# A change to a kernel

A Trainium2 kernel in raw Bass. Each change is traced through the code before it is run; then its result is given, and at the end why.

## The inputs

From the reference program:

~~~python
kernel_name = 'mk_flamingo_gated_d1_seqx_r4_4e4fe0'
~~~

The reference program's inputs, by name, type and shape:

~~~text
x: float32 [2, 1024, 256]
ctx_768: float32 [2, 64, 192]
g_xattn: float32 [1]
g_ffn: float32 [1]
L0_xattn_g_x: float32 [256]
L0_xattn_b_x: float32 [256]
L0_xattn_g_c: float32 [192]
L0_xattn_b_c: float32 [192]
L0_xattn_Wq: float32 [256, 1024]
L0_xattn_Wk: float32 [192, 1024]
L0_xattn_Wv: float32 [192, 1024]
L0_xattn_Wo: float32 [1024, 256]
L0_ffn_router_w: float32 [256, 8]
L0_ffn_router_b: float32 [8]
L0_ffn_w1: float32 [8, 256, 512]
L0_ffn_b1: float32 [8, 512]
L0_ffn_w2: float32 [8, 512, 256]
L0_ffn_b2: float32 [8, 256]
L0_ffn_sw1: float32 [2, 256, 512]
L0_ffn_sb1: float32 [2, 512]
L0_ffn_sw2: float32 [2, 512, 256]
L0_ffn_sb2: float32 [2, 256]
~~~

## The kernel

This version passes the check below. Parts that the changes do not touch are left out, as marked.

~~~python
import numpy as np
import concourse.bass as bass
from concourse import mybir
from contextlib import ExitStack
F32 = mybir.dt.float32
F32R = mybir.dt.float32r
I32 = mybir.dt.int32
U32 = mybir.dt.uint32
ALU = mybir.AluOpType
ACT = mybir.ActivationFunctionType
AX = mybir.AxisListType
P = 128
BATCH, SEQ, D = 2, 1024, 256
TOK = BATCH * SEQ
NT = TOK // P
TPB = SEQ // P
KD = D // P
# ... lines 18 to 21 left out
E, S, HID = 8, 2, 512
HC = HID // P
SHC = S * HC
TOPK = 2
SLOT_TILES = TOK * TOPK // P + E - 1
SLOTS = SLOT_TILES * P
SUB = 256
TPS = SUB // P
NSUB = TOK // SUB
# ... lines 31 to 39 left out
ROW = D + 1
GROUP_OUT = 4
COPIES = 3
GAP = 32
def build(nc, x, ctx, g_xattn, g_ffn, g_x, b_x, g_c, b_c, Wq, Wk, Wv, Wo,
          router_w, router_b, w1, b1, w2, b2, sw1, sb1, sw2, sb2, out):
    st = ExitStack()
    with st:
        def sb(name, shape, dt=F32):
            return st.enter_context(nc.sbuf_tensor(name, shape, dt))
# ... lines 50 to 53 left out
        x_slot = nc.dram_tensor("x_slot", [SLOTS, ROW], F32, kind="Internal").ap()
        y_tok = nc.dram_tensor("y_tok", [TOPK * TOK + SLOTS, D], F32, kind="Internal").ap()
        HT_WORDS, W_WORDS, SW_WORDS = SHC * SUB, E * HC * D, S * KD * HID
        AT_X = 0
        AT_COLS = AT_X + NT * D
        AT_Y = AT_COLS + 2 * KD * SUB
        AT_YT = AT_Y + NT * ROW
        AT_W = AT_YT + KD * TOK
# ... lines 62 to 68 left out
        sb("mapped", [P, END])
# ... lines 70 to 73 left out
        xs_all = at_words("xs_all", [P, NT, D], AT_X)
# ... lines 75 to 78 left out
        VW = split("VW", [P, BATCH, NPAIR, D], AT_W + 2 * A_WORDS, AT_W + 3 * A_WORDS)
        w1_raw = at_words("w1_raw", [P, E, KD, HID], AT_W)
        w1_s = split("w1", [P, E, KD, HID], AT_W + W_WORDS, AT_W)
        w2_raw = at_words("w2_raw", [P, E, HC, D], AT_W2)
        w2_s = split("w2", [P, E, HC, D], AT_COLS, AT_W2)
# ... lines 84 to 90 left out
        wo_sb = at_words("wo_sb", [P, NPAIR, D], AT_YT + KD * INNER)
# ... lines 92 to 102 left out
        (Eb0, Eb1, half_sum, zbuf, xn_raw, xn_hi, xn_lo, pt_hi, pt_lo, ybuf, yTb, vbd), scratch = row_of(AT_STEP, [
            ("Eb0", [P, H, CTX], F32), ("Eb1", [P, H, CTX], F32), ("half_sum", [P, H, CTX // 2], F32),
            ("zbuf", [P, 2, D], F32), ("xn_raw", [P, 2, KD, P], F32), ("xn_hi", [P, 2, KD, P], F32R),
            ("xn_lo", [P, 2, KD, P], F32R), ("pt_hi", [P, NPAIR, P], F32R), ("pt_lo", [P, NPAIR, P], F32R),
            ("ybuf", [P, 2, D], F32), ("yTb", [P, 2, KD, P], F32), ("vbd", [P, NPAIR, BATCH, P], F32)])
# ... lines 108 to 110 left out
        (zero_row, vec_rows, cvec_rows, b2_rows, st1, ones, before, iota_e_i, iota_tile_i, iota_slot_i, iota_e, iota_tile, iota_slot,
         oh, chosen, run_t0, run_t1, run_e0, run_e1, full_tile, tiles_e, start_e, tot, place, picked, pos_f, passed,
         emap_f, dif, ex, den), end = row_of(scratch, [
             ("zero_row", [P, ROW], F32), ("vec_rows", [NVEC, P], F32), ("cvec_rows", [NCVEC, CK], F32), ("b2_rows", [COPIES * GAP, D], F32),
             ("st1", [P, NT, 6], F32), ("ones", [P, P], F32),
             ("before", [P, P], F32),
             ("iota_e_i", [P, E], I32), ("iota_tile_i", [P, NT], I32), ("iota_slot_i", [P, SLOT_TILES], I32),
             ("iota_e", [P, E], F32), ("iota_tile", [P, NT], F32), ("iota_slot", [P, SLOT_TILES], F32),
             ("oh", [P, TOPK, NT, E], F32), ("chosen", [P, NT, E], F32),
# ... lines 120 to 122 left out
             ("tot", [P, NT, E], F32), ("place", [P, NT, E], F32), ("picked", [P, TOPK, NT, E], F32),
             ("pos_f", [P, TOPK, NT], F32), ("passed", [P, SLOT_TILES, E - 1], F32), ("emap_f", [P, SLOT_TILES], F32),
# ... lines 125 to 129 left out
            return (split(name + "_cols", [P, TPS, KD, P], cols_at, cols_at + KD * SUB),
                    at_words(name + "_stage", [P, 2, 2, SUB], stage_at),
                    split(name + "_hT", [P, SHC, SUB], stage_at + 4 * SUB, stage_at + 4 * SUB + HT_WORDS))
        early = shared_buffers("early", AT_COLS, AT_STEP)
        late = shared_buffers("late", AT_W + W_WORDS, AT_W + W_WORDS + 2 * KD * SUB)
        y_got = at_words("y_got", [P, TOPK, NT, D], AT_W)
        assert TOPK * NT * D <= W_WORDS and 2 * KD * SUB + 4 * SUB + 2 * HT_WORDS <= W_WORDS
        (xsl, xsT_hi, xsT_lo, hs, hr, hr_hi, hr_lo, ysl), end = row_of(AT_STEP, [
            ("xsl", [P, 2, ROW], F32), ("xsT_hi", [P, KD, P], F32R), ("xsT_lo", [P, KD, P], F32R),
            ("hs", [P, HID], F32), ("hr", [P, HC, P], F32), ("hr_hi", [P, 2, HC, P], F32R),
            ("hr_lo", [P, 2, HC, P], F32R), ("ysl", [P, 2, D], F32)])
        assert end <= AT_W2 and 2 * ROW <= 4 * SUB
        ident = sb("ident", [P, P])
        vec_col, cvec_col = sb("vec_col", [P, NVEC]), sb("cvec_col", [CK, NCVEC])
        sb1_col = vec_col[:, 0:SHC]
        gx_col, bx_col = (vec_col[:, SHC + i * KD:SHC + (i + 1) * KD] for i in range(2))
        gc_col, bc_col = (cvec_col[:, i * KC:(i + 1) * KC] for i in range(2))
        b1_col = vec_col[:, NVEC - E * HC:]
        b1_cur = sb("b1_cur", [P, 2, HC])
        rw_sb = sb("rw_sb", [P, KD, E])
        rb_bc = sb("rb_bc", [P, E])
        bias_rows = sb("bias_rows", [COPIES * GAP, D], F32R)
        gate = sb("gate", [P, 2])
# ... lines 153 to 159 stand in the diff
        stc, mvc, vec, rc = sb("stc", [P, 6]), sb("mvc", [P, 2]), sb("vec", [P, 1]), sb("rc", [P, 1])
        st2, mv2, ve2, r2 = sb("st2", [P, 2, 6]), sb("mv2", [P, 2, 2]), sb("ve2", [P, 2]), sb("r2", [P, 2])
        mx, sm, rinv = sb("mx", [P, 2, H]), sb("sm", [P, 2, H]), sb("rinv", [P, 2, H])
        lg = sb("lg", [P, 2, E])
        v8, i8 = sb("v8", [P, 2, 8]), sb("i8", [P, 2, 8], U32)
        val = sb("val", [P, NT, TOPK])
        idx = sb("idx", [P, NT, TOPK])
        pos = sb("pos", [P, TOPK, NT], I32)
        emap = sb("emap", [P, SLOT_TILES], I32)
        dest = sb("dest", [P, SLOT_TILES], I32)
        spare = sb("spare", [P, SLOT_TILES], I32)
        prob = sb("prob", [P, TOPK, NT])
        wgt = sb("wgt", [P, TOPK, NT])
        comb = sb("comb", [P, NT, BIAS_ROWS])
        comb_cur = sb("comb_cur", [P, TPS, COPIES * GAP])
        bias_w = sb("bias_w", [COPIES * GAP, SUB], F32R)
        ld_ctx, ld_cvec, ld_k, ld_v, ld_q, ld_o, ld_small, ld_gate, ld_b2 = (
            sem(n) for n in ("ld_ctx", "ld_cvec", "ld_k", "ld_v", "ld_q", "ld_o", "ld_small", "ld_gate", "ld_b2"))
        NX = 4
        ld_x = [sem(f"ld_x{i}") for i in range(NX)]
        ld_sw, ld_w1, ld_w2 = (sem(n) for n in ("ld_sw", "ld_w1", "ld_w2"))
        consts, consts_a, counters, zeros_ready, zero_filled, rows_zeroed, b2_hi, b2_ready = (
            sem(n) for n in ("consts", "consts_a", "counters", "zeros_ready", "zero_filled", "rows_zeroed", "b2_hi",
# ... lines 183 to 185 left out
        kv_zeroed, cvec_psum, cvec_ready, vec_psum, vec_ready, kv_psum, kv_ready, wqt_psum, wqt_ready = (
            sem(n) for n in ("kv_zeroed", "cvec_psum", "cvec_ready", "vec_psum", "vec_ready", "kv_psum", "kv_ready", "wqt_psum", "wqt_ready"))
        fold_psum, fold_hi, fold_lo, vw_psum, vw_hi, vw_lo = (
            sem(n) for n in ("fold_psum", "fold_hi", "fold_lo", "vw_psum", "vw_hi", "vw_lo"))
        st1_ready, mv1_ready, r1_step, r1_ready, tg_ready, htg_ready = (
            sem(n) for n in ("st1_ready", "mv1_ready", "r1_step", "r1_ready", "tg_ready", "htg_ready"))
# ... lines 192 to 205 left out
        cols_hi, cols_ready, comb_ready, ct_psum, bias_hi, cur_ready, sh_psum, sh_raw, sh_hi, sh_lo, acc_psum, acc_free = (
            sem(n) for n in ("cols_hi", "cols_ready", "comb_ready", "ct_psum", "bias_hi", "cur_ready", "sh_psum", "sh_raw",
                             "sh_hi", "sh_lo", "acc_psum", "acc_free"))
        second_choice, scattered = sem("second_choice"), sem("scattered")
        xsl_loaded = [sem(f"xsl_loaded{i}") for i in range(2)]
        xt_psum, xt_hi, xt_lo, b1_ready, h_psum, h_ready, ht_psum, ht_raw, ht_hi, ht_lo, ye_psum, ye_ready = (
            sem(n) for n in ("xt_psum", "xt_hi", "xt_lo", "b1_ready", "h_psum", "h_ready", "ht_psum", "ht_raw", "ht_hi",
                             "ht_lo", "ye_psum", "ye_ready"))
        y_stored = [sem(f"y_stored{i}") for i in range(2)]
        y_loaded = [sem(f"y_loaded{i}") for i in range(NT // GROUP_OUT)]
        bias_psum, bias_added = sem("bias_psum"), sem("bias_added")
        first_added, both_added, out_ready, out_stored = (
            sem(n) for n in ("first_added", "both_added", "out_ready", "out_stored"))
        x_rows = x.rearrange("b (t p) d -> p (b t) d", p=P)
        out_rows = out.rearrange("b (t p) d -> p (b t) d", p=P)
        x_slot_tiles = x_slot.rearrange("(s p) d -> s p d", p=P)
        y_tok_tiles = y_tok[0:TOPK * TOK, :].rearrange("(k t p) d -> p k t d", k=TOPK, p=P)
        block = st.enter_context(nc.Block())
        def at(t):
            return bass.ds(t, 1)
        def peeled(t):
            return isinstance(t, int)
# ... lines 228 to 234 stand in the diff
                if i in before:
                    before[i]()
                step(i, i % 2, lambda t: 0 <= t < NT, i)
            with eng.Fori(0, (LOOP1 - LOOP0) // 2) as j:
                for par in range(2):
                    step(LOOP0 + par + j * 2, par, lambda t: True, None)
            for i in range(LOOP1, STEPS.stop):
                if i in before:
                    before[i]()
                step(i, i % 2, lambda t: 0 <= t < NT, i)
        SW_PIECE = 2 * SW_WORDS // 8
        SW_STEPS = {-2: (0, 1), -1: (2, 3), 0: (4,), 1: (5,), 2: (6,), 3: (7,)}
        SPLIT_W1 = 2
        W1_PER = E // (EARLY - SPLIT_W1)
        LATER = (0, 1)
        HALVES = (range(0, PAIRS // 2), range(PAIRS // 2, PAIRS))
        def turn_of(c):
            return c - len(LATER) if not peeled(c) else EARLY - 1 - len(LATER) + c if c in LATER else c
        def shared_early(eng, step, biases):
            with eng.Fori(SPLIT_W1, EARLY - 1) as c:
                step(c, early, more=True)
            for c in LATER:
                biases(c)
            step(EARLY - 1, early, more=False)
        ROUTED0 = 5
        ROUTED1 = SLOT_TILES - 2
        UNROLL = 4
        assert (ROUTED1 - ROUTED0) % UNROLL == 0
        def routed(eng, step):
            for s in range(ROUTED0):
                step(s, s % 2)
            with eng.Fori(0, (ROUTED1 - ROUTED0) // UNROLL) as j:
                for u in range(UNROLL):
                    step(j * UNROLL + (u + ROUTED0), (u + ROUTED0) % 2)
            for s in range(ROUTED1, SLOT_TILES):
                step(s, s % 2)
# ... lines 271 to 273 left out
        def _(sp):
# ... lines 275 to 287 left out
            sp.dma_start(gate[:, 0:1], g_xattn.partition_broadcast(P)).then_inc(ld_gate, 16)
            sp.dma_start(gate[:, 1:2], g_ffn.partition_broadcast(P)).then_inc(ld_gate, 16)
# ... lines 290 to 295 left out
            sp.wait_ge(zeros_ready, 2)
            sp.dma_start(x_slot_tiles.rearrange("s p d -> p s d"),
                         zero_row[:, :].unsqueeze(1).broadcast_to([P, SLOT_TILES, ROW])).then_inc(zero_filled, 16)
# ... lines 299 to 304 left out
            sp.wait_ge(scattered, 16 * TOPK * NT)
# ... lines 306 to 312 left out
            with sp.Fori(0, (SLOT_TILES - 3) // 2) as j:
                for u in range(2):
                    load(j * 2 + (u + 2), u)
            load(SLOT_TILES - 1, (SLOT_TILES - 1) % 2)
            sp.wait_ge(ye_psum, SLOT_TILES)
            sp.wait_ge(y_stored[0], 16 * ((SLOT_TILES + 1) // 2))
            sp.wait_ge(y_stored[1], 16 * (SLOT_TILES // 2))
            for g in range(NT // GROUP_OUT):
                tiles = slice(g * GROUP_OUT, (g + 1) * GROUP_OUT)
                for k in range(TOPK):
                    sp.dma_start(y_got[:, k, tiles, :], y_tok_tiles[:, k, tiles, :]).then_inc(y_loaded[g], 16)
            with sp.Fori(0, NT // TPS) as t:
                sp.wait_ge(out_ready, t * TPS + TPS)
                tiles = bass.ds(t * TPS, TPS)
                sp.dma_start(out_rows[:, tiles, :], xs_all[:, tiles, :]).then_inc(out_stored, 16)
            sp.wait_ge(out_stored, 16 * NT // TPS)
        @block.gpsimd
        def _(pool):
            nc.gpsimd.memset(minus_half[:, :], -0.5).then_inc(consts_a, 1)
            nc.gpsimd.memset(eps_col[:, :], EPS).then_inc(consts_a, 1)
            nc.gpsimd.memset(ones[:, :], 1.0).then_inc(consts_a, 1)
            pool.wait_ge(consts_a, 3)
            nc.gpsimd.affine_select(out=ident[:, :], in_=ones[:, :], compare_op=ALU.is_equal, fill=0.0, base=0,
                                    pattern=[[-1, P]], channel_multiplier=1).then_inc(consts, 1)
            nc.gpsimd.affine_select(out=before[:, :], in_=ones[:, :], compare_op=ALU.is_gt, fill=0.0, base=0,
                                    pattern=[[1, P]], channel_multiplier=-1).then_inc(consts, 1)
            nc.gpsimd.memset(kbd[:, :, :, :], 0.0).then_inc(kv_zeroed, 1)
            pool.wait_ge(cmv_ready, 1)
            nc.gpsimd.tensor_scalar(vec[:, :], mvc[:, 1:2], EPS, None, ALU.add).then_inc(cve_ready, 1)
# ... lines 342 to 347 stand in the diff
                pool.wait_ge(mv1_ready, end)
                nc.gpsimd.tensor_scalar(ve1[:, g], mv1[:, g, 1], EPS, None, ALU.add).then_inc(r1_step, 1)
                pool.wait_ge(r1_step, n + 1)
                nc.gpsimd.tensor_tensor(ra[:, g], ve1[:, g], minus_half[:, g], ALU.pow).then_inc(r1_step, 1)
                pool.wait_ge(r1_step, n + 2)
                nc.gpsimd.tensor_tensor(rq[:, g], ra[:, g], ra[:, g], ALU.mult).then_inc(r1_step, 1)
                pool.wait_ge(r1_step, n + 3)
                nc.gpsimd.tensor_tensor(rq[:, g], rq[:, g], mv1[:, g, 1], ALU.mult).then_inc(r1_step, 1)
                pool.wait_ge(r1_step, n + 4)
                nc.gpsimd.tensor_scalar(rq[:, g], rq[:, g], EPS, None, ALU.add).then_inc(r1_step, 1)
                pool.wait_ge(r1_step, n + 5)
# ... lines 359 to 379 stand in the diff
            def step(i, par, has, fixed):
                q = 1 - par
                if has(i + 1):
                    pool.wait_ge(exp_ready, i + 2)
                    if fixed is None or i >= 0:
                        pool.wait_ge(sum_ready, i + 1)
                    nc.gpsimd.tensor_tensor(half_sum[:, :, :], Eb[q][:, :, 0:CTX // 2], Eb[q][:, :, CTX // 2:], ALU.add
                                            ).then_inc(half_ready, 1)
                if has(i - 1):
                    pool.wait_ge(mv2_ready, i)
                    nc.gpsimd.tensor_tensor(ve2[:, q:q + 1], mv2[:, q, 1:2], eps_col[:, :], ALU.add).then_inc(ve2_ready, 1)
                    pool.wait_ge(ve2_ready, i)
                    nc.gpsimd.tensor_tensor(r2[:, q:q + 1], ve2[:, q:q + 1], minus_half[:, 0:1], ALU.pow
                                            ).then_inc(r2_ready, 1)
                if has(i + 1):
                    pool.wait_ge(rcp_ready, i + 2)
                    for g in range(2):
                        heads = slice(g * H // 2, (g + 1) * H // 2)
                        nc.gpsimd.tensor_tensor(Eb[q][:, heads, :], Eb[q][:, heads, :],
                                                rinv[:, q, heads].unsqueeze(2).broadcast_to([P, H // 2, CTX]), ALU.mult
                                                ).then_inc(p_ready, 1)
                if has(i + 3):
                    pool.wait_ge(xn_hi_ready, i + 4)
                    nc.gpsimd.tensor_tensor(xn_lo[:, q, :, :], xn_raw[:, q, :, :], xn_hi[:, q, :, :].bitcast(F32),
                                            ALU.subtract).then_inc(xn_ready, 1)
                if fixed in SW_STEPS:
                    for n in SW_STEPS[fixed]:
                        piece = slice(n * SW_PIECE, (n + 1) * SW_PIECE)
                        pool.wait_ge(sw_hi_ready, n + 1)
                        nc.gpsimd.tensor_tensor(sw_s[1][:, piece], sw_raw[:, piece], sw_s[0][:, piece].bitcast(F32),
                                                ALU.subtract).then_inc(sw_ready, 1)
            (cols_h, cols_l), stage, (hT_h, hT_l) = early
            def columns_rest(c):
# ... lines 413 to 419 stand in the diff
                    pair = slice(2 * j, 2 * j + 2)
                    nc.gpsimd.tensor_tensor(hT_l[:, pair, :], stage[:, j % 2, :, :], hT_h[:, pair, :].bitcast(F32),
                                            ALU.subtract).then_inc(sh_lo, 1)
                columns_rest(c + 1)
            pool.wait_ge(pos_ready, 1)
            pool.wait_ge(y_kept, NT)
            pool.wait_ge(zero_filled, 16)
            for k in range(TOPK):
                if k:
                    pool.wait_ge(scattered, 16 * NT)
                    name_rows(k)
                pool.wait_ge(second_choice, k + 1)
                for t in range(NT):
                    nc.gpsimd.indirect_dma_start(x_slot, bass.IndirectOffsetOnAxis(ap=pos[:, k, t:t + 1], axis=0),
                                                 y_all[:, t, :], None).then_inc(scattered, 16)
            for e in range(1, E, 2):
                pool.wait_ge(w2_hi_ready, e + 1)
                nc.gpsimd.tensor_tensor(w2_s[1][:, e, :, :], w2_raw[:, e, :, :], w2_s[0][:, e, :, :].bitcast(F32),
                                        ALU.subtract).then_inc(w2_pool, 1)
            for s in range(SLOT_TILES):
                pool.wait_ge(ye_ready, s + 1)
                nc.gpsimd.indirect_dma_start(y_tok, bass.IndirectOffsetOnAxis(ap=dest[:, s:s + 1], axis=0),
                                             ysl[:, s % 2, :], None).then_inc(y_stored[s % 2], 16)
        @block.scalar
# ... lines 444 to 449 stand in the diff
                act.dma_start(vec_rows[at_row:at_row + n, :], v).then_inc(ld_small, 16)
                at_row += n
            act.wait_ge(cvec_psum, 1)
            act.wait_ge(cnt_psum, 1)
            nc.scalar.activation(cvec_col[:, :], bank[0][0:CK, 2 * P:2 * P + NCVEC], ACT.Copy).then_inc(cvec_ready, 1)
            act.wait_ge(cvec_ready, 1)
            for k in range(KC):
                nc.scalar.activation(cnT[0:CK, k, :], bank[0][0:CK, k * P:(k + 1) * P], ACT.Identity,
                                     bias=bc_col[:, k:k + 1], scale=gc_col[:, k:k + 1]).then_inc(cnt_ready, 1)
            def blocks(dst, n, src, scale):
                act.wait_ge(kv_psum, n + 1)
                g = n % 2
                src = src[:, :].rearrange("p (c b j) -> p c b j", c=NPAIR // 2, b=BATCH)
                for a in range(2):
                    rows = slice(a * DH, (a + 1) * DH)
                    nc.scalar.activation(dst[rows, g * 4:(g + 1) * 4, :, a * CTX:(a + 1) * CTX], src[rows],
                                         ACT.Copy, scale=float(scale)).then_inc(kv_ready, 1)
            act.wait_ge(kv_zeroed, 2)
            for n in range(2):
                blocks(kbd, n, bank[1 + n], SCALE)
# ... lines 470 to 477 stand in the diff
                    k, c = n // 4, (n % 4) * 2
                    nc.scalar.activation(A[0][:, :, k, c * P:(c + 2) * P].rearrange("p b (c n) -> p c b n", c=2),
                                         bank[n % 4 + 1].rearrange("p (c b n) -> p c b n", c=2, b=BATCH), ACT.Copy
                                         ).then_inc(fold_hi, 1)
            def values_out():
                for n in range(2):
                    blocks(vbd, 2 + n, bank[V_BANKS[n]], 1.0)
                for n, (b, c) in enumerate(VW_ORDER):
                    act.wait_ge(vw_psum, n + 1)
# ... lines 487 to 492 stand in the diff
                    if fixed is None or i >= 1:
                        act.wait_ge(o_psum, i)
                    for g in range(2):
                        act.wait_ge(pt_psum, i * 2 + (g + 1))
                        last = nc.scalar.activation(pt_hi[:, g * 4:(g + 1) * 4, :],
                                                    bank[6 + g][:, :].rearrange("p (c n) -> p c n", c=4), ACT.Copy)
                    last.then_inc(pt_hi_ready, 1)
                if has(i + 1):
                    act.wait_ge(sub_ready, i + 2)
                    nc.scalar.activation(Eb[q][:, :, :], Eb[q][:, :, :], ACT.Exp).then_inc(exp_ready, 1)
                if has(i + 3):
                    act.wait_ge(zt_psum, i + 4)
                    if fixed is None or i >= -1:
                        act.wait_ge(s_psum, i + 2)
                    for k in range(KD):
                        last = nc.scalar.activation(xn_raw[:, q, k, :], bank[0][:, k * P:(k + 1) * P], ACT.Identity,
                                                    bias=bx_col[:, k:k + 1], scale=gx_col[:, k:k + 1])
                    last.then_inc(xn_raw_ready, 1)
                    act.wait_ge(xn_raw_ready, i + 4)
                    nc.scalar.activation(xn_hi[:, q, :, :], xn_raw[:, q, :, :], ACT.Copy).then_inc(xn_hi_ready, 1)
                if has(i - 3):
                    act.wait_ge(idx_ready, i - 2)
                    nc.scalar.activation(val[:, at(i - 3), :].rearrange("p a k -> p (a k)"), v8[:, q, 0:TOPK], ACT.Copy
                                         ).then_inc(top_kept, 1)
                    nc.scalar.activation(idx[:, at(i - 3), :].rearrange("p a k -> p (a k)"), i8[:, q, 0:TOPK], ACT.Copy
                                         ).then_inc(top_kept, 1)
                if has(i - 1):
                    act.wait_ge(yt_psum, i)
                    if fixed is None or i >= 3:
                        act.wait_ge(l_psum, i - 2)
                    src = bank[7][:, 0:D].rearrange("p (k n) -> p k n", k=KD)
# ... lines 524 to 526 left out
                    nc.scalar.activation(y_all[:, at(i - 1), 0:D].rearrange("p a d -> p (a d)"), ybuf[:, q, :], ACT.Copy
                                         ).then_inc(y_kept, 1)
                if fixed in SW_STEPS:
                    act.wait_ge(ld_sw, 32)
                    for n in SW_STEPS[fixed]:
# ... lines 532 to 551 left out
            attention(act, step, {-2: fold_out, -1: values_out, NT - 2: first_columns,
# ... lines 553 to 556 left out
            nc.scalar.activation(ex[:, :], dif[:, :], ACT.Exp).then_inc(ex_ready, 1)
# ... lines 558 to 569 left out
            def turned(s, par):
                act.wait_ge(xt_psum, s + 1)
                nc.scalar.activation(xsT_hi[:, :, :], bank[par][:, 0:D].rearrange("p (k n) -> p k n", k=KD), ACT.Copy
                                     ).then_inc(xt_hi, 1)
            def output(s, par):
# ... lines 575 to 577 left out
                nc.scalar.activation(ysl[:, par, :], bank[6 + par][:, 0:D], ACT.Copy).then_inc(ye_ready, 1)
            def step(s, par):
                if not peeled(s) or s + 1 < SLOT_TILES:
                    turned(s + 1, 1 - par)
                else:
                    act.wait_ge(h_psum, SLOT_TILES)
# ... lines 584 to 597 left out
            act.wait_ge(scattered, 16 * TOPK * NT)
# ... lines 599 to 603 left out
            routed(act, step)
            for s in (SLOT_TILES - 2, SLOT_TILES - 1):
# ... lines 606 to 611 left out
        def _(pe):
# ... lines 613 to 620 left out
            def heads(w, g, out):
# ... lines 622 to 626 left out
                last.then_inc(kv_psum, 1)
# ... lines 628 to 642 left out
                for n in range(8):
                    if n >= 4:
                        pe.wait_ge(fold_lo, n - 3)
                    for u in range(2):
                        k, c = n // 4, (n % 4) * 2 + u
                        last = nc.tensor.matmul(bank[n % 4 + 1][:, u * 2 * P:(u + 1) * 2 * P], wqT[:, c, k, :],
                                                kbd[:, c, :, :], start=True, stop=True)
                    last.then_inc(fold_psum, 1)
                pe.wait_ge(fold_lo, 8)
            def values():
                pe.wait_ge(ld_v, 16)
                pe.wait_ge(vec_ready, 1)
                for g in range(2):
                    heads(wv_sb, g, bank[V_BANKS[g]])
                pe.wait_ge(ld_o, 16)
                for n, (b, c0) in enumerate(VW_ORDER):
                    if n == 0:
                        pe.wait_ge(kv_ready, 6)
                    if n == 3:
                        pe.wait_ge(kv_ready, 8)
                    if n >= len(VW_BANKS):
                        pe.wait_ge(vw_lo, n + 1 - len(VW_BANKS))
                    for u in range(2):
# ... lines 666 to 672 stand in the diff
                if has(i):
                    for c in range(NPAIR):
                        if c % 4 == 0:
                            pe.wait_ge(p_ready, i * 2 + (c // 4 + 1))
                        if c == NPAIR // 2 and (fixed is None or i >= 2):
                            pe.wait_ge(yt_ready, i - 1)
                        last = nc.tensor.transpose(bank[6 + c // 4][:, (c % 4) * P:(c % 4 + 1) * P],
                                                   Eb[par][:, 2 * c:2 * c + 2, :].rearrange("p h j -> p (h j)"), ident[:, :])
                        if c % 4 == 3:
                            last.then_inc(pt_psum, 1)
                if has(i + 3):
                    pe.wait_ge(z_ready, i + 4)
                    if fixed is None or i >= 3:
                        pe.wait_ge(l_ready, i - 2)
                    if fixed is None or i >= -2:
                        pe.wait_ge(xn_raw_ready, i + 3)
                    for k in range(KD):
                        last = nc.tensor.transpose(bank[0][:, k * P:(k + 1) * P], zbuf[:, q, k * P:(k + 1) * P], ident[:, :])
                    last.then_inc(zt_psum, 1)
                if has(i + 2):
                    pe.wait_ge(xn_ready, i + 3)
                    if fixed is None or i >= 0:
                        pe.wait_ge(sub_ready, i + 1)
# ... lines 696 to 702 left out
                                                               ].rearrange("p b n -> p (b n)"),
                                                        start=(n == 0), stop=(n == 3 * KD - 1))
                                n += 1
                    last.then_inc(s_psum, 1)
                if has(i - 2):
                    pe.wait_ge(yt_ready, i - 1)
                    if has(i + 3):
                        pe.wait_ge(xn_raw_ready, i + 4)
                    if fixed is not None and i >= 3:
                        pe.wait_ge(l_ready, i - 2)
                    for k in range(KD):
                        last = nc.tensor.matmul(bank[0][:, 0:E], yTb[:, par, k, :], rw_sb[:, k, :],
                                                start=(k == 0), stop=(k == KD - 1))
                    last.then_inc(l_psum, 1)
                def output(parts, start, stop):
                    b = i // TPB
                    n = 0
                    for p_part, v_part in parts:
                        for c in range(NPAIR):
                            last = nc.tensor.matmul(bank[1][:, 0:D], p_part[:, c, :],
                                                    v_part[:, at(b), c, :].rearrange("p b n -> p (b n)"),
                                                    start=start and n == 0, stop=stop and n == NPAIR - 1)
                            n += 1
# ... lines 726 to 731 stand in the diff
                    pe.wait_ge(pt_lo_ready, i + 1)
                if has(i - 1):
                    pe.wait_ge(y_ready, i)
                    for k in range(KD):
                        last = nc.tensor.transpose(bank[7][:, k * P:(k + 1) * P], ybuf[:, q, k * P:(k + 1) * P], ident[:, :])
                    last.then_inc(yt_psum, 1)
                if has(i):
                    output(((pt_lo, VW[0]),), False, True).then_inc(o_psum, 1)
            def hidden(c, buffers, pairs=range(PAIRS)):
                (cols_h, cols_l), _, _ = buffers
                pe.wait_ge(cols_ready, c + 1)
                for j in pairs:
                    if not peeled(c) or c >= 1:
                        pe.wait_ge(sh_raw, (c - 1) * PAIRS + (j + 1))
                    for u in range(2):
                        s, hc = (2 * j + u) // HC, (2 * j + u) % HC
                        n = 0
                        for w_part, x_part in ((sw1_s[0], cols_h), (sw1_s[1], cols_h), (sw1_s[0], cols_l)):
                            for k in range(KD):
                                last = nc.tensor.matmul(bank[2 + j][:, u * SUB:(u + 1) * SUB],
                                                        w_part[:, s, k, hc * P:(hc + 1) * P], x_part[:, :, k, :],
                                                        start=(n == 0), stop=(n == 3 * KD - 1))
                                n += 1
                    last.then_inc(sh_psum, 1)
            def bias_columns(c):
                pe.wait_ge(comb_ready, turn_of(c) + 1)
                for t in range(TPS):
                    last = nc.tensor.transpose(bank[0][0:COPIES * GAP, t * P:(t + 1) * P], comb_cur[:, t, :], ident[:, :])
                last.then_inc(ct_psum, 1)
            def bias_products(c, start, done):
                pe.wait_ge(cur_ready, turn_of(c) + 1)
                for t in range(TPS):
                    nc.tensor.matmul(bank[6 + t][:, 0:D], bias_w[:, t * P:(t + 1) * P], bias_rows[:, :], start=start, stop=True
                                     ).then_inc(done, 1)
            def project(c, buffers, with_bias=True):
                _, _, (hT_h, hT_l) = buffers
                def products(j, h_part, w_parts, start=False, stop=False):
                    for t in range(TPS):
                        for m in (2 * j, 2 * j + 1):
                            for w_part in w_parts:
                                last = nc.tensor.matmul(bank[6 + t][:, 0:D], h_part[:, m, t * P:(t + 1) * P], w_part[:, m, :],
# ... lines 773 to 790 left out
            attention(pe, step, {-2: fold, -1: values, NT: lambda: hidden_first(0), NT + 1: lambda: hidden_first(1)})
# ... lines 792 to 819 left out
            def give(s, par):
# ... lines 821 to 825 left out
                for h_part, w_part in ((hr_hi, w2_s[0]), (hr_hi, w2_s[1]), (hr_lo, w2_s[0])):
                    for m in range(HC):
                        last = nc.tensor.matmul(bank[6 + par][:, 0:D], h_part[:, par, m, :],
# ... lines 829 to 832 left out
            def step(s, par):
# ... lines 834 to 845 left out
                if not peeled(s) or s + 1 < SLOT_TILES:
# ... lines 847 to 862 left out
            routed(pe, step)
            give(SLOT_TILES - 2, (SLOT_TILES - 2) % 2)
            hidden(EARLY, late, range(0, 1))
            give(SLOT_TILES - 1, (SLOT_TILES - 1) % 2)
            hidden(EARLY, late, range(1, PAIRS))
            bias_columns(EARLY)
            pe.wait_ge(ye_ready, SLOT_TILES)
# ... lines 870 to 873 left out
        def _(dve):
# ... lines 875 to 884 left out
                for t in range(first, end):
                    if t % (NT // NX) == 0:
                        dve.wait_ge(ld_x[t // (NT // NX)], 16)
                    nc.vector.bn_stats(st1[:, t, :], xs_all[:, t, :]).then_inc(st1_ready, 1)
            def moments(first, end):
                for t in range(first, end):
                    dve.wait_ge(st1_ready, t + 1)
                    nc.vector.bn_aggr(mv1[:, t, :], st1[:, t, :]).then_inc(mv1_ready, 1)
            statistics(*GROUPS[0])
            moments(*GROUPS[0])
            for n in range(4):
                dve.wait_ge(wqt_psum, n + 1)
                src = bank[3 + n].rearrange("p (c k n) -> p c k n", c=2, k=KD)
                nc.vector.tensor_copy(wqT[:, n * 2:(n + 1) * 2, :, :], src).then_inc(wqt_ready, 1)
            dve.wait_ge(r1_ready, 1)
            def fold_rest():
                for n in range(8):
                    dve.wait_ge(fold_psum, n + 1)
                    dve.wait_ge(fold_hi, n + 1)
                    k, c = n // 4, (n % 4) * 2
                    part = [a[:, :, k, c * P:(c + 2) * P].rearrange("p b (c n) -> p c b n", c=2) for a in A]
                    nc.vector.tensor_tensor(part[1], bank[n % 4 + 1].rearrange("p (c b n) -> p c b n", c=2, b=BATCH),
                                            part[0].bitcast(F32), ALU.subtract).then_inc(fold_lo, 1)
                    statistics(GROUPS[1][0] + n, GROUPS[1][0] + n + 1)
                moments(*GROUPS[1])
            def values_rest():
                statistics(GROUPS[1][0] + 8, NT)
                moments(*GROUPS[2])
                for n, (b, c) in enumerate(VW_ORDER):
                    dve.wait_ge(vw_psum, n + 1)
                    dve.wait_ge(vw_hi, n + 1)
# ... lines 916 to 921 stand in the diff
                dve.wait_ge(b2_hi, 1)
# ... lines 923 to 929 stand in the diff
                nc.vector.tensor_copy(iota_tile[:, :], iota_tile_i[:, :]).then_inc(htg_ready, 1)
                nc.vector.tensor_copy(iota_slot[:, :], iota_slot_i[:, :]).then_inc(htg_ready, 1)
            def alone():
                dve.wait_ge(consts, 2)
            def step(i, par, has, fixed):
                q = 1 - par
                if has(i - 1):
                    dve.wait_ge(o_psum, i)
                    row = xs_all[:, at(i - 1), :].rearrange("p a d -> p (a d)")
                    nc.vector.scalar_tensor_tensor(row, bank[1][:, 0:D], tg[:, 0:1], row, ALU.mult, ALU.add
                                                   ).then_inc(x1_ready, 1)
                    alone()
                    dve.wait_ge(x1_ready, i)
                    nc.vector.bn_stats(st2[:, q, :], row).then_inc(st2_ready, 1)
                if has(i + 4):
                    if fixed == 0:
                        dve.wait_ge(r1_ready, len(GROUPS))
                    if fixed is None or i >= -2:
                        dve.wait_ge(zt_psum, i + 3)
                    t = i + 4
                    nc.vector.tensor_scalar(zbuf[:, par, :], xs_all[:, at(t), :].rearrange("p a d -> p (a d)"),
                                            mv1[:, at(t), 0:1].rearrange("p a d -> p (a d)"), r1[:, at(t)],
                                            ALU.subtract, ALU.mult).then_inc(z_ready, 1)
# ... lines 953 to 967 left out
                if has(i - 1):
                    dve.wait_ge(r2_ready, i)
                    if fixed is None or i >= 3:
# ... lines 971 to 980 left out
                if has(i - 2):
                    if fixed is None or i >= 4:
# ... lines 983 to 988 left out
                if has(i + 2):
                    dve.wait_ge(max_ready, i + 3)
                    if fixed is None or i >= 0:
# ... lines 992 to 998 left out
            attention(dve, step, {-2: fold_rest, -1: values_rest, LOOP1: small_things})
            def columns_rest(c, buffers):
                cols_h, cols_l = buffers[0]
                dve.wait_ge(cols_hi, c + 1)
                nc.vector.tensor_tensor(cols_l[:, :, :, :], yT[:, bass.ds(c * TPS, TPS), :, :],
                                        cols_h[:, :, :, :].bitcast(F32), ALU.subtract).then_inc(cols_ready, 1)
# ... lines 1005 to 1010 left out
            def bias_weights(c):
                nc.vector.tensor_copy(
                    comb_cur[:, :, :].rearrange("p t (n e) -> p t n e", n=COPIES)[:, :, :, 0:BIAS_ROWS],
# ... lines 1014 to 1022 left out
            def add_shared(c, t, done, there=acc_psum):
                dve.wait_ge(there, c * TPS + (t + 1))
                row = xs_all[:, at(c * TPS + t), :].rearrange("p a d -> p (a d)")
                nc.vector.scalar_tensor_tensor(row, bank[6 + t][:, 0:D], half_tg[:, 0:1], row, ALU.mult, ALU.add
# ... lines 1027 to 1035 left out
            for k in range(TOPK):
# ... lines 1037 to 1073 left out
            link(nc.vector.tensor_tensor(passed[:, :, :], iota_slot[:, :].unsqueeze(2).broadcast_to([P, SLOT_TILES, E - 1]),
                                         ends[:, 0:E - 1].unsqueeze(1).broadcast_to([P, SLOT_TILES, E - 1]), ALU.is_ge))
# ... lines 1076 to 1081 left out
            link(nc.vector.tensor_scalar(wgt[:, :, :], prob[:, :, :], tg[:, 1:2], None, ALU.mult))
            for k in range(TOPK):
# ... lines 1084 to 1091 left out
            def shared_step(c, buffers, more):
# ... lines 1093 to 1097 left out
                if more:
                    columns_rest(c + 1, buffers)
# ... lines 1100 to 1111 left out
            def turned(s, par):
                dve.wait_ge(xt_hi, s + 1)
                nc.vector.tensor_tensor(dest[:, at(s)], xsl[:, par, D:].bitcast(I32), spare[:, at(s)], ALU.min)
                nc.vector.tensor_tensor(xsT_lo[:, :, :], bank[par][:, 0:D].rearrange("p (k n) -> p k n", k=KD),
# ... lines 1116 to 1120 left out
            def step(s, par):
# ... lines 1122 to 1127 left out
                if not peeled(s) or s + 1 < SLOT_TILES:
                    turned(s + 1, 1 - par)
                else:
                    columns_rest(EARLY, late)
# ... lines 1132 to 1142 left out
            routed(dve, step)
            hidden_left(SLOT_TILES - 1, (SLOT_TILES - 1) % 2)
            def add_routed(t):
                if t % GROUP_OUT == 0:
                    dve.wait_ge(y_loaded[t // GROUP_OUT], 16 * TOPK)
                dve.wait_ge(acc_free, min(t + 1, EARLY * TPS) + 2)
                row = xs_all[:, t, :]
                for k in range(TOPK):
                    if k:
                        dve.wait_ge(first_added, t + 1)
                    last = k == TOPK - 1 and t < LAST * TPS
# ... lines 1154 to 1157 left out
            for c in range(EARLY, NSUB):
# ... lines 1159 to 1166 left out
                if c < LAST:
                    columns_rest(c + 1, late)
# ... lines 1169 to 1179 left out
def kernel(**inputs):
# ... lines 1181 to 1190 left out
    out = nc.dram_tensor("out_0", (BATCH, SEQ, D), F32, kind="ExternalOutput").ap()
# ... lines 1192 to 1194 left out
~~~

## The check

Each version is built for the chip and then run in the instruction-level simulator with its race detector on. The run must end, and the outputs must be finite and agree with the reference within bounds. A version can fail by a data race, a semaphore race, a deadlock, NaN or inf, wrong values, a read of memory that it has not written, or a refusal by the build. The simulator fills memory that was never written with NaN and refuses most reads of bytes that still belong to an earlier tile.

## Change 1, to the kernel above

~~~diff
--- before.py
+++ after.py
@@ -153,7 +153,7 @@
         tg = sb("tg", [P, 2])
         half_tg = sb("half_tg", [P, 1])
         minus_half = sb("minus_half", [P, NT])
-        eps_col = sb("eps_col", [P, 1])
+        eps_col, warm = sb("eps_col", [P, 1]), sb("warm", [P, 1])
         mv1 = sb("mv1", [P, NT, 2])
         ve1 = sb("ve1", [P, NT])
         ra, rq, rb, r1 = (sb(n, [P, NT]) for n in ("ra", "rq", "rb", "r1"))
@@ -228,7 +228,7 @@
         STEPS = range(-LEAD, NT + 3)
         LOOP0, LOOP1 = LEAD, NT - LEAD
         V_BANKS = (6, 7)
-        VW_BANKS = (1, 4, 5, 6, 7)
+        VW_BANKS = (4, 5, 1, 6, 7)
         VW_ORDER = ((0, 0), (0, 2), (1, 0), (1, 2), (0, 4), (0, 6), (1, 4), (1, 6))
         def attention(eng, step, before={}):
             for i in range(STEPS.start, LOOP0):
@@ -342,6 +342,14 @@
             pool.wait_ge(cve_ready, 1)
             nc.gpsimd.tensor_tensor(rc[:, :], vec[:, :], minus_half[:, 0:1], ALU.pow).then_inc(crc_ready, 1)
             nc.gpsimd.memset(vbd[:, :, :, :], 0.0).then_inc(kv_zeroed, 1)
+            nc.gpsimd.iota(iota_e_i[:, :], [[1, E]], base=0, channel_multiplier=0).then_inc(counters, 1)
+            nc.gpsimd.iota(iota_tile_i[:, :], [[P, NT]], base=0, channel_multiplier=0).then_inc(counters, 1)
+            nc.gpsimd.iota(iota_slot_i[:, :], [[1, SLOT_TILES]], base=0, channel_multiplier=0).then_inc(counters, 1)
+            nc.gpsimd.iota(spare[:, :], [[P, SLOT_TILES]], base=TOPK * TOK, channel_multiplier=1).then_inc(counters, 1)
+            nc.gpsimd.memset(comb_cur[:, :, :], 0.0).then_inc(counters, 1)
+            nc.gpsimd.memset(zero_row[:, 0:D], 0.0).then_inc(zeros_ready, 1)
+            nc.gpsimd.iota(zero_row[:, D:].bitcast(I32), [[1, 1]], base=TOPK * TOK + SLOTS, channel_multiplier=0
+                           ).then_inc(zeros_ready, 1)
             def twice(group):
                 first, end = GROUPS[group]
                 g, n = slice(first, end), group * 6
@@ -359,21 +367,13 @@
                 nc.gpsimd.tensor_tensor(rb[:, g], rq[:, g], minus_half[:, g], ALU.pow).then_inc(r1_step, 1)
                 pool.wait_ge(r1_step, n + 6)
                 nc.gpsimd.tensor_tensor(r1[:, g], ra[:, g], rb[:, g], ALU.mult).then_inc(r1_ready, 1)
+            def first_names():
+                pool.wait_ge(kv_psum, 4)
+                name_rows(0)
             def others():
                 for group in range(1, len(GROUPS)):
                     twice(group)
             twice(0)
-            def counters_and_zeros():
-                nc.gpsimd.iota(iota_e_i[:, :], [[1, E]], base=0, channel_multiplier=0).then_inc(counters, 1)
-                nc.gpsimd.iota(iota_tile_i[:, :], [[P, NT]], base=0, channel_multiplier=0).then_inc(counters, 1)
-                nc.gpsimd.iota(iota_slot_i[:, :], [[1, SLOT_TILES]], base=0, channel_multiplier=0).then_inc(counters, 1)
-                nc.gpsimd.iota(spare[:, :], [[P, SLOT_TILES]], base=TOPK * TOK, channel_multiplier=1).then_inc(counters, 1)
-                nc.gpsimd.memset(comb_cur[:, :, :], 0.0).then_inc(counters, 1)
-                nc.gpsimd.memset(zero_row[:, 0:D], 0.0).then_inc(zeros_ready, 1)
-                nc.gpsimd.iota(zero_row[:, D:].bitcast(I32), [[1, 1]], base=TOPK * TOK + SLOTS, channel_multiplier=0
-                               ).then_inc(zeros_ready, 1)
-                pool.wait_ge(kv_psum, 4)
-                name_rows(0)
             def name_rows(choice):
                 return nc.gpsimd.iota(y_all[:, :, D:].bitcast(I32), [[P, NT], [1, 1]], base=choice * TOK,
                                       channel_multiplier=1).then_inc(second_choice, 1)
@@ -413,7 +413,7 @@
                 pool.wait_ge(cols_hi, c + 1)
                 nc.gpsimd.tensor_tensor(cols_l[:, :, :, :], yT[:, c * TPS:(c + 1) * TPS, :, :],
                                         cols_h[:, :, :, :].bitcast(F32), ALU.subtract).then_inc(cols_ready, 1)
-            attention(pool, step, {-1: others, 0: counters_and_zeros, NT - 1: lambda: columns_rest(0)})
+            attention(pool, step, {-1: others, NT - 2: first_names, NT - 1: lambda: columns_rest(0)})
             for c in LATER:
                 for j in range(PAIRS):
                     pool.wait_ge(sh_hi, c * PAIRS + j + 1)
@@ -444,6 +444,8 @@
         def _(act):
             for n, v in enumerate((g_c, b_c)):
                 act.dma_start(cvec_rows[n * KC:(n + 1) * KC, :], v.rearrange("(k p) -> k p", p=CK)).then_inc(ld_cvec, 16)
+            act.wait_ge(consts_a, 1)
+            nc.scalar.activation(warm[:, :], minus_half[:, 0:1], ACT.Exp)
             at_row = 0
             for v, n in ((sb1.rearrange("s (m p) -> (s m) p", p=P), SHC), (g_x.rearrange("(k p) -> k p", p=P), KD),
                          (b_x.rearrange("(k p) -> k p", p=P), KD), (b1.rearrange("e (m p) -> (e m) p", p=P), E * HC)):
@@ -470,8 +472,6 @@
             act.wait_ge(vec_psum, 1)
             nc.scalar.activation(vec_col[:, :], bank[7][:, 0:NVEC], ACT.Copy).then_inc(vec_ready, 1)
             act.wait_ge(vec_ready, 1)
-            act.wait_ge(ld_gate, 32)
-            nc.scalar.activation(tg[:, :], gate[:, :], ACT.Tanh).then_inc(tg_ready, 1)
             def fold_out():
                 for n in range(8):
                     act.wait_ge(fold_psum, n + 1)
@@ -487,6 +487,8 @@
                     nc.scalar.activation(VW[0][:, b, c:c + 2, :],
                                          bank[VW_BANKS[n % len(VW_BANKS)]].rearrange("p (c n) -> p c n", c=2),
                                          ACT.Copy).then_inc(vw_hi, 1)
+                act.wait_ge(ld_gate, 32)
+                nc.scalar.activation(tg[:, :], gate[:, :], ACT.Tanh).then_inc(tg_ready, 1)
             def step(i, par, has, fixed):
                 q = 1 - par
                 if has(i):
@@ -666,7 +668,7 @@
                         last = nc.tensor.matmul(bank[VW_BANKS[n % len(VW_BANKS)]][:, u * D:(u + 1) * D],
                                                 vbd[:, c0 + u, b, :], wo_sb[:, c0 + u, :], start=True, stop=True)
                     last.then_inc(vw_psum, 1)
-                pe.wait_ge(vw_lo, 8)
+                pe.wait_ge(vw_lo, 7)
                 pe.wait_ge(ld_b2, (2 + 2 * COPIES) * 16)
             def step(i, par, has, fixed):
                 q = 1 - par
@@ -726,6 +728,8 @@
                     return last
                 if has(i):
                     pe.wait_ge(pt_hi_ready, i + 1)
+                    if fixed == 0:
+                        pe.wait_ge(vw_lo, 8)
                     if fixed is None or i >= 1:
                         pe.wait_ge(x1_ready, i)
                     output(((pt_hi, VW[0]), (pt_hi, VW[1])), True, False)
@@ -916,6 +920,7 @@
                     nc.vector.tensor_tensor(VW[1][:, b, c:c + 2, :],
                                             bank[VW_BANKS[n % len(VW_BANKS)]].rearrange("p (c n) -> p c n", c=2),
                                             VW[0][:, b, c:c + 2, :].bitcast(F32), ALU.subtract).then_inc(vw_lo, 1)
+                dve.wait_ge(tg_ready, 1)
             def small_things():
                 dve.wait_ge(ld_b2, (2 + 2 * COPIES) * 16)
                 nc.vector.tensor_copy(bias_rows[:, :], b2_rows[:, :]).then_inc(b2_hi, 1)
@@ -923,7 +928,6 @@
                 r = slice(2 * GAP, 3 * GAP)
                 nc.vector.tensor_tensor(bias_rows[r, :], b2_rows[r, :], bias_rows[r, :].bitcast(F32), ALU.subtract
                                         ).then_inc(b2_ready, 1)
-                dve.wait_ge(tg_ready, 1)
                 nc.vector.tensor_scalar(half_tg[:, :], tg[:, 1:2], 1.0 / S, None, ALU.mult).then_inc(htg_ready, 1)
                 dve.wait_ge(counters, 5)
                 nc.vector.tensor_copy(iota_e[:, :], iota_e_i[:, :]).then_inc(htg_ready, 1)
~~~

### Trace

1. The hunks, in order.
- New tile `warm` [P, 1].
- `VW_BANKS` goes from (1, 4, 5, 6, 7) to (4, 5, 1, 6, 7).
- Pool: four iotas, `memset(comb_cur)` and the two `zero_row` writes move from before step 0 to just after `memset(vbd)`. Semaphores `counters`, `zeros_ready`.
- Pool: `first_names` keeps `wait_ge(kv_psum, 4)` and `name_rows(0)`, and now runs before step NT - 2 = 14.
- ACT: `wait_ge(consts_a, 1)`, then an Exp of `minus_half[:, 0:1]` into `warm`.
- ACT: the Tanh into `tg` moves from before the attention to the end of `values_out`.
- PE: `values` ends on `vw_lo` 7 instead of 8; `wait_ge(vw_lo, 8)` is added at `fixed == 0`.
- DVE: `wait_ge(tg_ready, 1)` moves from `small_things` to the end of `values_rest`.

2. The new ACT wait. Pool writes three memsets, each with `.then_inc(consts_a, 1)`: `minus_half`, `eps_col`, `ones`. Its own wait is `pool.wait_ge(consts_a, 3)`, the full count. The new wait asks for 1. Can an increment other than that of `minus_half` meet it? All three come from one queue, in program order. The Trainium skill, "GPSIMD Engine Reference", states that an instruction completes when all eight cores are done, that each core starts instruction N+1 only after finishing its share of N, and warns that consecutive instructions are no barrier between cores. The three memsets cover all 128 partitions, so each core does its 16 partitions of `minus_half` first. The second memset cannot complete on all cores before the first has. The value 1 therefore means `minus_half` is written. The printed code also waits on partial counts of one engine's increments elsewhere: `pe.wait_ge(kv_ready, 6)` of 8.

3. The Exp itself. Input and output are fp32 SBUF, [128, 1]; exp(-0.5) is finite. `warm` is its own tile, and no printed line reads it. The instruction has no increment, but nothing else touches `warm`. `minus_half` has no later writer in the printed code. Its neighbours on ACT are `dma_start`s into `cvec_rows` and `vec_rows`, which share no bytes with it. Pool issues the memset first with no wait, so this cannot block.

4. Banks of the value fold. With n = 0..7 the banks are now 4, 5, 1, 6, 7, 4, 5, 1; before they were 1, 4, 5, 6, 7, 1, 4, 5. PE, ACT and DVE all index `VW_BANKS[n % 5]`, so writer and readers agree.
- n = 0, 1, 2: banks 4, 5, 1. The fold used banks 1 to 4 and ends with `pe.wait_ge(fold_lo, 8)`. Bank 5 held `wqT` source (`bank[3 + n]`), copied before the fold's matmuls could read `wqT`.
- Step -2 lies between. Its printed PE writes go to bank 0; `has(i)` is false, so bank 1 is untouched. The bank of the score matmuls is in lines left out. The set {1, 4, 5} written by n = 0..2 is unchanged, with no wait between those three in either order.
- n = 3, 4: banks 6, 7, after `kv_ready` 8, when ACT has emptied `V_BANKS`.
- n = 5, 6, 7: waits `vw_lo` 1, 2, 3 free the groups n = 0, 1, 2, the same banks 4, 5, 1.

5. The weaker end of `values`. `vw_lo` reaches 7 when DVE has read groups 0..6. DVE waits `vw_hi` n + 1 first, so ACT's reads of those groups are done too. Only group 7 is open: bank 1, (b, c) = (1, 6). Does PE write bank 1 before the wait for 8? Step -1: `has(-1)` is false, so no `output`; `has(2)` writes bank 0; `has(1)` writes scores. Step 0: transposes into banks 6, 7, bank 0, scores, then `wait_ge(vw_lo, 8)` under `fixed == 0`, then `output` into `bank[1][:, 0:D]`, reading `VW[0]` and `VW[1]`. Step 0 is peeled if LOOP0 = LEAD > 0; `STEPS` starts at -LEAD and the hooks at -2 require it. The score bank is not printed. Scores of tile i + 2 are written while tile i - 1's result in bank 1 may still await DVE, and `x1_ready` is waited only afterwards, which points away from bank 1. The wait for 8 closes bank 1 and `VW`.

6. Can that wait hang? DVE's `values_rest` needs `vw_psum` 8 and `vw_hi` 8, both produced in the hooks before step -1 on PE and ACT. Neither depends on PE step -1 or 0.

7. `tg`. The first printed read is `tg[:, 0:1]` at step i = 1. DVE now waits `tg_ready` 1 before step -1. ACT's Tanh follows the eight `vw_hi` copies and `ld_gate` 32, the full count of two DMAs. DVE has done all its `vw_lo` by then, so no cycle forms. `half_tg` and `wgt` are later on DVE, behind the same wait. The removed ACT block carried only `ld_gate`, which moved with it.

8. The earlier Pool writes. `spare` and `comb_cur` are own tiles. `zero_row` and the three `iota_*_i` sit in `row_of(scratch, ...)`, past `vbd`. Does an early buffer share these bytes? Lines 62 to 73 and 92 to 110, with `kbd`, `wqT`, `cnT` and the weight staging, are largely left out. Printed neighbours in that row (`vec_rows`, `cvec_rows`, `st1`, `ones`) are in use from the start and `zero_row` lies first, directly between `vbd` and `vec_rows`, both live early. No printed alias exists. Counts: `counters` gets 5, matching `wait_ge(counters, 5)`; `zeros_ready` gets 2, matching SP's wait. SP passes that wait sooner, so the zero fill of `x_slot` and the SP lines 299 to 304 may issue sooner; those lines and 290 to 295 are left out. The wait left behind, `kv_psum` 4, guards `y_all`, which these writes do not touch.

9. `name_rows(0)` later. It writes column D of `y_all`; ACT writes `y_all[..., 0:D]`, other bytes. `kv_psum` 4 is long met at step 14, a peeled step, since hooks at NT - 2 exist on ACT and LOOP1 = NT - LEAD. The name resolves at call time, after its `def`. The scatter waits `second_choice` k + 1 = 1 before reading. For k = 1 the rewrite follows `scattered` 256.

10. Weighing. No printed line gives a certain fault. The riskiest new access is PE's write of bank 1 at step 0 while group 7 may be unread, closed by `pe.wait_ge(vw_lo, 8)` under `fixed == 0`. Next come the partial wait on `consts_a`, closed by per-core order, and the earlier scratch writes, whose aliasing is partly unprinted. If something fails, a data race there is likeliest. The version is expected to pass.

Verdict before the run: it passes the check (chance of passing: 77 in 100).

### Result

The version passed the check.

## Why change 1 passed

A near version deadlocked:

~~~text
DeadlockException: Deadlock detected!
simulate(): machine quiescent with 46 timeline(s) still parked — deadlock:
  core 0 I-1621: parked on SemWait { wait: SyncWait { sync_type: semaphore, id: 145, ant_name: Some("vw_lo"), wait_mode: sem_ge_imm, wait_value: Some(1), wait_reg: None }, receive_overhead_ns: 29 }
  core 0 I-164: parked on SemWait { wait: SyncWait { sync_type: semaphore, id: 168, ant_name: Some("o_psum"), wait_mode: sem_ge_imm, wait_value: Some(16), wait_reg: None }, receive_overhead_ns: 0 }
[cut]
~~~

From that version to this one:

~~~diff
--- before.py
+++ after.py
@@ -913,5 +913,4 @@
                 moments(*GROUPS[1])
             def values_rest():
-                dve.wait_ge(tg_ready, 1)
                 statistics(GROUPS[1][0] + 8, NT)
                 moments(*GROUPS[2])
@@ -922,4 +921,5 @@
                                             bank[VW_BANKS[n % len(VW_BANKS)]].rearrange("p (c n) -> p c n", c=2),
                                             VW[0][:, b, c:c + 2, :].bitcast(F32), ALU.subtract).then_inc(vw_lo, 1)
+                dve.wait_ge(tg_ready, 1)
             def small_things():
                 dve.wait_ge(ld_b2, (2 + 2 * COPIES) * 16)
~~~

The change moves the Tanh into `tg` to the end of ACT's `values_out`, behind the eight copies that raise `vw_hi`. DVE's `dve.wait_ge(tg_ready, 1)` must then stand where nothing that ACT needs to reach the Tanh lies behind it. The deciding rule comes from the code: a wait holds back all later instructions of its engine.

The near version had that wait first in `values_rest`, and the cycle closes. DVE gives no `vw_lo` until `tg_ready` arrives. With five `VW_BANKS`, PE at n = 5 runs `pe.wait_ge(vw_lo, n + 1 - len(VW_BANKS))`, value 1, so `vw_psum` stops at 5. ACT at n = 5 waits for `vw_psum` 6 and never reaches the Tanh. The message shows I-1621 parked on `vw_lo` with value 1, and that PE wait is the only printed wait on `vw_lo` with this value. I-164, on `o_psum` 16, is likely downstream, since PE never reaches `output`; the message does not name its engine, and the one printed wait with this value, DVE's at step 16, lies behind the stall.

This version puts the wait after the loop that raises `vw_lo` eight times. PE gets 1, 2 and 3, ACT finishes its copies, and the Tanh runs. The wait still precedes the first printed read, `tg[:, 0:1]` at step 1.

The other delicate place is bank 1: with `values` ending on `vw_lo` 7, `pe.wait_ge(vw_lo, 8)` under `fixed == 0` guards `output`. A version without that wait was not run.

The trace in hindsight. Step 7 decided it: the moved `tg_ready` wait follows all eight `vw_lo` increments, so no cycle forms. Step 6 is true but incomplete: it leaves out that `vw_psum` 6 to 8 need DVE's own `vw_lo` 1 to 3, the loop that the near version blocked. Step 5 rested on a guess about the unprinted score bank and on LEAD > 0. Step 8 rested on left-out aliasing lines and SP lines, and step 4 on the score bank. The pass settles these, and the partial wait on `consts_a`, for the simulator's check; a chip was not run.

To carry over. When an increment moves later on one engine, list every wait that now stands before it and follow each to its producer. Check that the consumer's wait for that increment does not precede increments of its own, such as bank-free signals, that those producers need.
